# A change to a kernel

A Trainium2 kernel in Tile for eight cores. Each change is traced through the code before it is run; then its result is given, and at the end why.

## The inputs

From the reference program:

~~~python
kernel_name = 'mk_seq_postln_d1_jaxref_r8_f91312'
~~~

The reference program's inputs, by name, type and shape, before any split over the cores:

~~~text
L0_attn_X: bfloat16 [16, 512, 128]
L0_attn_Wq: bfloat16 [128, 128]
L0_attn_bq: bfloat16 [128]
L0_attn_Wk: bfloat16 [128, 128]
L0_attn_bk: bfloat16 [128]
L0_attn_Wv: bfloat16 [128, 128]
L0_attn_bv: bfloat16 [128]
L0_ffn_gate_weight: bfloat16 [8, 128]
L0_ffn_gate_bias: bfloat16 [8]
L0_ffn_up_weights: bfloat16 [8, 64, 128]
L0_ffn_down_weights: bfloat16 [8, 128, 64]
L0_ffn_shared_up_weight: bfloat16 [256, 128]
L0_ffn_shared_down_weight: bfloat16 [128, 256]
~~~

## The kernel

This version passes the check below.

~~~python
import math
import numpy as np
import ml_dtypes
import concourse.bass as bass
import concourse.tile as tile
from concourse import mybir
from concourse.libnrt import ArmIdentity, PhysicalAddress, get_dma_mask_from_physical
BF = mybir.dt.bfloat16
F32 = mybir.dt.float32
ACT = mybir.ActivationFunctionType
ALU = mybir.AluOpType
AX = mybir.AxisListType
NB = 2
S = 512
E = 128
EPS = 1e-5
def input_shard_spec():
    return {"L0_attn_X": (("core_a", "core_b", "hbm"), None, None)}
def _root_of(arm):
    chip = int(arm) // 8 * 8
    for k in range(chip, chip + 8):
        other = ArmIdentity(k, n=128)
        if other.logical % 8 == 0:
            return other.pa
    raise AssertionError
def kernel(tc, ins, outs):
    nc = tc.nc
    out = outs[0]
    X = ins["L0_attn_X"]
    ident = np.eye(E)
    center = np.eye(E) - 1.0 / E
    mask = np.where(np.arange(E)[:, None] > np.arange(E)[None, :], -1e30, 0.0)
    table = np.concatenate([ident, center, mask], axis=1).astype(ml_dtypes.bfloat16)
    table_d = nc.inline_tensor(table, name="consts_tbl")
    off = np.tile(-(np.arange(8) % 4) * 1e-30, (128, 1)).astype(np.float32)
    off_d = nc.inline_tensor(off, name="off_tbl")
    with (
        tc.tile_pool(name="const", bufs=1) as cp,
        tc.tile_pool(name="work", bufs=2) as wp,
        tc.tile_pool(name="gate", bufs=2) as gp,
        tc.tile_pool(name="psum", bufs=1, space=bass.MemoryType.PSUM) as pp,
    ):
        def ps(name, tag, bufs, shape=(128, 512), dt=F32):
            return pp.tile(list(shape), dt, name=name, tag=tag, bufs=bufs)
        x_sb = [cp.tile([128, 4, E], BF, name=f"x_sb{b}") for b in range(NB)]
        cst = cp.tile([128, 3 * E], BF, name="cst")
        wq = cp.tile([E, E], BF, name="wq")
        wk = cp.tile([E, E], BF, name="wk")
        wv = cp.tile([E, E], BF, name="wv")
        bk = cp.tile([E, 1], BF, name="bk")
        bv = cp.tile([E, 1], BF, name="bv")
        gw = cp.tile([8, E], BF, name="gw")
        gb = cp.tile([128, 8], BF, name="gb")
        offs = cp.tile([128, 8], F32, name="offs")
        up = cp.tile([128, 4, E], BF, name="up")
        dn = cp.tile([E, 8, 64], BF, name="dn")
        sup = cp.tile([128, 2, E], BF, name="sup")
        sdn = cp.tile([E, 256], BF, name="sdn")
        nc.sync.dma_start(out=x_sb[0][:], in_=X[0].rearrange("(p k) e -> p k e", k=4))
        nc.scalar.dma_start(out=cst[:], in_=table_d[:, :])
        nc.sync.dma_start(out=wq[:], in_=ins["L0_attn_Wq"][:, :])
        nc.scalar.dma_start(out=wk[:], in_=ins["L0_attn_Wk"][:, :])
        nc.sync.dma_start(out=x_sb[1][:], in_=X[1].rearrange("(p k) e -> p k e", k=4))
        nc.scalar.dma_start(out=wv[:], in_=ins["L0_attn_Wv"][:, :])
        nc.gpsimd.dma_start(out=bk[:], in_=ins["L0_attn_bk"][:].unsqueeze(1))
        nc.gpsimd.dma_start(out=bv[:], in_=ins["L0_attn_bv"][:].unsqueeze(1))
        nc.sync.dma_start(
            out=up[:],
            in_=ins["L0_ffn_up_weights"].rearrange("e i h -> (e i) h").rearrange("(p c) h -> p c h", c=4),
        )
        nc.sync.dma_start(
            out=sup[:], in_=ins["L0_ffn_shared_up_weight"].rearrange("(p c) h -> p c h", c=2)
        )
        nc.gpsimd.dma_start(out=gw[:], in_=ins["L0_ffn_gate_weight"][:, :])
        nc.gpsimd.dma_start(out=gb[:], in_=ins["L0_ffn_gate_bias"][:].partition_broadcast(128))
        nc.gpsimd.dma_start(out=offs[:], in_=off_d[:, :])
        nc.sync.dma_start(out=dn[:], in_=ins["L0_ffn_down_weights"].rearrange("e h i -> h e i"))
        nc.sync.dma_start(out=sdn[:], in_=ins["L0_ffn_shared_down_weight"][:, :])
        idn = cst[:, 0:E]
        cen = cst[:, E : 2 * E]
        msk = cst[:, 2 * E : 3 * E]
        ones1 = cp.tile([1, E], BF, name="ones1")
        onesE = cp.tile([E, 1], BF, name="onesE")
        nc.vector.memset(ones1[:], 1.0)
        nc.vector.memset(onesE[:], 1.0 / E)
        powers = {}
        for value in (-0.5, -0.25, 0.5):
            powers[value] = cp.tile([128, 1], F32, name=f"pow{len(powers)}")
            nc.vector.memset(powers[value][:], value)
        def power(value, shape):
            ap = powers[value][:]
            while len(ap.shape) < len(shape):
                ap = ap.unsqueeze(1)
            return ap.to_broadcast(shape)
        scale = 1.0 / math.sqrt(E)
        mm = nc.tensor.matmul
        xT = [cp.tile([E, S], BF, name=f"xT{b}") for b in range(NB)]
        def transpose_x(b):
            t = ps("xtp", "tp", 2, (128, 4, E), BF)
            for k in range(4):
                nc.tensor.transpose(t[:, k, :], x_sb[b][:, k, :], idn)
            nc.vector.tensor_copy(out=xT[b][:].rearrange("e (p k) -> e k p", k=4), in_=t[:])
        aT = cp.tile([E, E], BF, name="aT")
        cb = cp.tile([E, 1], F32, name="cb")
        wvc = cp.tile([E, E], BF, name="wvc")
        bvc = cp.tile([1, 4, E], BF, name="bvc")
        upT = cp.tile([E, 6, 128], BF, name="upT")
        gT = cp.tile([E, 8], BF, name="gT")
        dnc = cp.tile([128, 6, E], BF, name="dnc")
        def prep_qk():
            t = ps("w_ps", "tp", 2)
            mm(t[:, 0:E], lhsT=wk[:], rhs=wq[:], start=True, stop=True)
            mm(t[:, E : E + 1], lhsT=wq[:], rhs=bk[:], start=True, stop=True)
            nc.vector.tensor_scalar(aT[:], t[:, 0:E], scale, None, ALU.mult)
            nc.vector.tensor_scalar(cb[:], t[:, E : E + 1], scale, None, ALU.mult)
        def prep_v():
            t = ps("w_ps", "tp", 2)
            mm(t[:, 0:E], lhsT=wv[:], rhs=cen, start=True, stop=True)
            mm(t[0:1, E : 2 * E], lhsT=bv[:], rhs=cen, start=True, stop=True)
            nc.vector.tensor_copy(out=wvc[:], in_=t[:, 0:E])
            nc.vector.tensor_copy(
                out=bvc[:], in_=t[0:1, E : 2 * E].unsqueeze(1).to_broadcast([1, 4, E])
            )
        def prep_up():
            t = ps("u_ps", "tp", 2, (128, 4, E), BF)
            for c in range(4):
                nc.tensor.transpose(t[:, c, :], up[:, c, :], idn)
            nc.scalar.copy(upT[:, 0:4, :], t[:])
            t = ps("u_ps", "tp", 2, (128, 4, E), BF)
            for c in range(2):
                nc.tensor.transpose(t[:, c, :], sup[:, c, :], idn)
            nc.tensor.transpose(t[:, 2, 0:8], gw[:], cst[0:8, 0:8])
            nc.scalar.copy(upT[:, 4:6, :], t[:, 0:2, :])
            nc.scalar.copy(gT[:], t[:, 2, 0:8])
        def prep_down():
            t = ps("d_ps", "tp", 2, (128, 4, E))
            flat = dn[:].rearrange("h e i -> h (e i)")
            for c in range(4):
                mm(t[:, c, :], lhsT=flat[:, c::4], rhs=cen, start=True, stop=True)
            nc.scalar.copy(dnc[:, 0:4, :], t[:])
            t = ps("d_ps", "tp", 2, (128, 4, E))
            for c in range(2):
                mm(t[:, c, :], lhsT=sdn[:, c::2], rhs=cen, start=True, stop=True)
            nc.scalar.copy(dnc[:, 4:6, :], t[:, 0:2, :])
        hT = [cp.tile([E, S], BF, name=f"hT{b}") for b in range(NB)]
        stat = [cp.tile([128, 4, 9], F32, name=f"stat{b}") for b in range(NB)]
        def attention(b):
            t = ps("y_ps", "mm", 5)
            mm(t[:], lhsT=aT[:], rhs=xT[b][:], start=True, stop=True)
            yT = wp.tile([E, S], BF, name="yT")
            nc.scalar.activation(yT[:], t[:], ACT.Identity, bias=cb[:])
            v = ps("v_ps", "mm", 5, (128, 4, E))
            mm(v[:].rearrange("p k e -> p (k e)"), lhsT=ones1[:], rhs=bvc[:].rearrange("p k e -> p (k e)"), start=True, stop=False, skip_group_check=True)
            for j in range(4):
                mm(v[:, j, :], lhsT=xT[b][:, j * E : (j + 1) * E], rhs=wvc[:], start=False, stop=j == 3, skip_group_check=True)
            nm = wp.tile([128, 4], F32, name="nm")
            z = wp.tile([128, 4], F32, name="z")
            P = []
            for j in range(4):
                n = S - j * E
                s = ps("s_ps", "mm", 5)
                mm(s[:, 0:n], lhsT=yT[:, j * E : (j + 1) * E], rhs=xT[b][:, j * E :], start=True, stop=False)
                mm(s[:, 0:E], lhsT=idn, rhs=msk, start=False, stop=True)
                nc.vector.tensor_reduce(nm[:, j : j + 1], s[:, 0:n], AX.X, ALU.max, negate=True)
                p = wp.tile([128, n], BF, name=f"p{j}")
                nc.scalar.activation(p[:], s[:, 0:n], ACT.Exp, bias=nm[:, j : j + 1], accum_out=z[:, j : j + 1])
                P.append(p)
            rz = wp.tile([128, 4], F32, name="rz")
            nc.vector.reciprocal(rz[:], z[:])
            vz = wp.tile([128, 4, E], BF, name="vz")
            nc.vector.tensor_tensor(vz[:], v[:], rz[:].unsqueeze(2).to_broadcast([128, 4, E]), ALU.mult)
            h = ps("h_ps", "mm", 5)
            mm(h[:], lhsT=cen, rhs=xT[b][:], start=True, stop=False)
            for j in range(4):
                mm(h[:, j * E :], lhsT=vz[:, j, :], rhs=P[j][:], start=False, stop=j == 3)
            nc.vector.tensor_copy(out=hT[b][:], in_=h[:])
            hL = wp.tile([E, S], BF, name="hL")
            nc.vector.tensor_tensor(hL[:], h[:], hT[b][:], ALU.subtract)
            sq = wp.tile([E, S], BF, name="sq")
            nc.scalar.activation(sq[:], h[:], ACT.Square)
            g = ps("g_ps", "tp", 2, (128, 4, 9))
            for k in range(4):
                mm(g[:, k, 0:8], lhsT=hT[b][:, k::4], rhs=gT[:], start=True, stop=False)
                mm(g[:, k, 0:8], lhsT=hL[:, k::4], rhs=gT[:], start=False, stop=True)
            for k in range(4):
                mm(g[:, k, 8:9], lhsT=sq[:, k::4], rhs=onesE[:], start=True, stop=True)
            nc.vector.tensor_copy(out=stat[b][:], in_=g[:])
        cw = [cp.tile([128, 4, 8], BF, name=f"cw{b}") for b in range(NB)]
        sw = [cp.tile([128, 4, 1], BF, name=f"sw{b}") for b in range(NB)]
        eps2 = [cp.tile([128, 4], F32, name=f"eps2{b}") for b in range(NB)]
        def routing(b):
            T = 4
            var = stat[b][:, :, 8]
            eng = nc.vector
            def tile_(name, *shape):
                return gp.tile([128, T, *shape], F32, name=name)
            rstd = tile_("rstd", 1)
            ve = tile_("ve", 1)
            nc.vector.tensor_scalar(ve[:, :, 0], var, EPS, None, ALU.add)
            nc.gpsimd.tensor_tensor(rstd[:], ve[:], power(-0.5, [128, T, 1]), ALU.pow)
            nc.gpsimd.tensor_tensor(sw[b][:], ve[:], power(-0.25, [128, T, 1]), ALU.pow)
            nc.vector.tensor_scalar(eps2[b][:], ve[:, :, 0], EPS, None, ALU.mult)
            l = tile_("l", 8)
            eng.tensor_tensor(l[:], stat[b][:, :, 0:8], rstd[:].to_broadcast([128, T, 8]), ALU.mult)
            ex = tile_("ex", 8)
            nc.scalar.activation(ex[:], l[:], ACT.Exp, scale=-1.0)
            eng.tensor_scalar(ex[:], ex[:], 1.0, None, ALU.add)
            sc = tile_("sc", 8)
            nc.vector.reciprocal(sc[:], ex[:])
            sfc = tile_("sfc", 8)
            eng.tensor_tensor(sfc[:], sc[:], gb[:].unsqueeze(1).to_broadcast([128, T, 8]), ALU.add)
            pr = sfc[:].rearrange("p t (g a k) -> p t g a k", g=2, a=2)
            mx = tile_("mx", 2, 2)
            mn = tile_("mn", 2, 2)
            eng.tensor_tensor(mx[:], pr[:, :, :, :, 0], pr[:, :, :, :, 1], ALU.max)
            eng.tensor_tensor(mn[:], pr[:, :, :, :, 0], pr[:, :, :, :, 1], ALU.min)
            top = tile_("top", 2, 2)
            lo = tile_("lo", 2)
            lm = tile_("lm", 2)
            eng.tensor_tensor(top[:, :, 0, :], mx[:, :, :, 0], mx[:, :, :, 1], ALU.max)
            eng.tensor_tensor(lo[:], mx[:, :, :, 0], mx[:, :, :, 1], ALU.min)
            eng.tensor_tensor(lm[:], mn[:, :, :, 0], mn[:, :, :, 1], ALU.max)
            eng.tensor_tensor(top[:, :, 1, :], lo[:], lm[:], ALU.max)
            gs = tile_("gs", 2)
            eng.tensor_tensor(gs[:], top[:, :, 0, :], top[:, :, 1, :], ALU.add)
            gm = tile_("gm", 2)
            eng.tensor_tensor(gm[:, :, 0], gs[:, :, 0], gs[:, :, 1], ALU.is_ge)
            eng.tensor_tensor(gm[:, :, 1], gs[:, :, 0], gs[:, :, 1], ALU.is_lt)
            mk = tile_("mk", 2, 4)
            eng.tensor_tensor(
                mk[:], sfc[:].rearrange("p t (g a) -> p t g a", g=2),
                gm[:].unsqueeze(3).to_broadcast([128, T, 2, 4]), ALU.mult,
            )
            mkf = mk[:].rearrange("p t g a -> p t (g a)")
            eng.tensor_tensor(mkf, mkf, offs[:].unsqueeze(1).to_broadcast([128, T, 8]), ALU.add)
            ts = tile_("ts", 2, 2)
            eng.tensor_tensor(ts[:], top[:], gm[:].unsqueeze(2).to_broadcast([128, T, 2, 2]), ALU.mult)
            t12 = tile_("t12", 2)
            eng.tensor_tensor(t12[:], ts[:, :, :, 0], ts[:, :, :, 1], ALU.add)
            th = tile_("th", 1)
            nc.vector.scalar_tensor_tensor(th[:, :, 0], t12[:, :, 0], 0.0, t12[:, :, 1], ALU.min, ALU.max)
            eng.tensor_scalar(th[:], th[:], -1e-30, None, ALU.max)
            sel = tile_("sel", 8)
            eng.tensor_tensor(sel[:], mkf, th[:].to_broadcast([128, T, 8]), ALU.is_ge)
            eng.tensor_tensor(sel[:], sel[:], sc[:], ALU.mult)
            den = tile_("den", 1)
            nc.vector.tensor_reduce(den[:, :, 0], sel[:], AX.X, ALU.add)
            nc.vector.tensor_scalar(den[:], den[:], 1e-20, None, ALU.add)
            nc.vector.reciprocal(den[:], den[:])
            eng.tensor_tensor(den[:], den[:], rstd[:], ALU.mult)
            eng.tensor_tensor(sel[:], sel[:], den[:].to_broadcast([128, T, 8]), ALU.mult)
            nc.vector.tensor_scalar(sel[:], sel[:], 2.5, None, ALU.mult)
            nc.gpsimd.tensor_tensor(cw[b][:], sel[:], power(0.5, [128, T, 8]), ALU.pow)
        o_sb = [cp.tile([128, 4, E], BF, name=f"o_sb{b}") for b in range(NB)]
        def ffn(b):
            cwr = wp.tile([128, 4, 8, 16], BF, name="cwr")
            nc.gpsimd.tensor_copy(out=cwr[:], in_=cw[b][:].unsqueeze(3).to_broadcast([128, 4, 8, 16]))
            wr = ps("wr_ps", "wgt", 1)
            for k in range(4):
                mm(
                    wr[:, k * E : (k + 1) * E],
                    lhsT=cwr[:, k].rearrange("p e i -> p (e i)"), rhs=idn, start=True, stop=True,
                )
            wrs = wp.tile([128, S], BF, name="wrs")
            nc.scalar.copy(wrs[:].rearrange("p (t k) -> p k t", k=4), wr[:].rearrange("p (k t) -> p k t", k=4))
            ws = ps("wr_ps", "wgt", 1)
            for k in range(4):
                mm(ws[:, k * E : (k + 1) * E], lhsT=sw[b][:, k, :].to_broadcast([128, 128]), rhs=idn, start=True, stop=True)
            wss = wp.tile([128, S], BF, name="wss")
            nc.scalar.copy(wss[:].rearrange("p (t k) -> p k t", k=4), ws[:].rearrange("p (k t) -> p k t", k=4))
            zc = ps("zc", "mm", 5, (128, 4, E))
            for k in range(4):
                mm(zc[:, k, :], lhsT=hT[b][:, k::4], rhs=idn, start=k == 0, stop=False, skip_group_check=True)
            for c in range(6):
                u = ps("u2_ps", "mm", 5)
                mm(u[:], lhsT=upT[:, c, :], rhs=hT[b][:], start=True, stop=True)
                q = wp.tile([128, S], BF, name="q", bufs=3)
                nc.vector.scalar_tensor_tensor(q[:], u[:], 0.0, (wrs if c < 4 else wss)[:], ALU.max, ALU.mult)
                q2 = wp.tile([128, S], BF, name="q2", bufs=3)
                nc.scalar.activation(q2[:], q[:], ACT.Square)
                for k in range(4):
                    mm(zc[:, k, :], lhsT=q2[:, k::4], rhs=dnc[:, c, :], start=False, stop=c == 5, skip_group_check=True)
            v2 = wp.tile([128, 4], F32, name="v2")
            junk = wp.tile([128, E], BF, name="junk")
            for k in range(4):
                nc.scalar.activation(junk[:], zc[:, k, :], ACT.Square, scale=1.0 / math.sqrt(E), accum_out=v2[:, k : k + 1])
            r2 = wp.tile([128, 4], F32, name="r2")
            nc.vector.tensor_tensor(r2[:], v2[:], eps2[b][:], ALU.add)
            nc.gpsimd.tensor_tensor(r2[:], r2[:], power(-0.5, [128, 4]), ALU.pow)
            nc.vector.tensor_tensor(o_sb[b][:], zc[:], r2[:].unsqueeze(2).to_broadcast([128, 4, E]), ALU.mult)
        transpose_x(0)
        prep_qk()
        prep_v()
        transpose_x(1)
        prep_up()
        prep_down()
        attention(0)
        routing(0)
        attention(1)
        ffn(0)
        routing(1)
        ffn(1)
        recv = [[cp.tile([128, 4, E], BF, name=f"recv{r}_{b}") for b in range(NB)] for r in range(8)]
        shared = [recv[r][b][:] for r in range(1, 8) for b in range(NB)]
        outv = out.rearrange("(r b) (p k) e -> r b p k e", b=NB, k=4)
        with tc.collective(replica_groups=[list(range(8))], shared_outs=shared, sems=NB) as cc:
            for arm in tc.SwitchCoreId([mybir.EngineType.Pool, mybir.EngineType.SP], n=128):
                rank = arm.logical % 8
                root = _root_of(arm)
                if rank:
                    mask_ = get_dma_mask_from_physical(arm.pa.phys, root.phys)
                    for b in range(NB):
                        cc.remote_dma(
                            recv[rank][b][:], o_sb[b][:], remote_sem=cc.sems[b],
                            pid=root.pnc, routing_id=root.rid, dma_engine_mask=mask_,
                        )
                else:
                    cc.wait_entry_barrier(synchronizes=[])
                    for b in range(NB):
                        nc.sync.dma_start(out=outv[0, b], in_=o_sb[b][:])
                    for b in range(NB):
                        total = 0
                        chip = int(arm) // 8 * 8
                        for k in range(chip, chip + 8):
                            if k != int(arm):
                                total += bin(get_dma_mask_from_physical(k, root.phys)).count("1")
                        cc.wait_inc(cc.sems[b], total, acquire=[recv[r][b][:] for r in range(1, 8)])
                        for r in range(1, 8):
                            nc.sync.dma_start(out=outv[r, b], in_=recv[r][b][:])
~~~

## The check

Each version is built for the chip and then run in the instruction-level simulator with its race detector on. The run must end, and the outputs must be finite and agree with the reference within bounds. A version can fail by a data race, a semaphore race, a deadlock, NaN or inf, wrong values, a read of memory that it has not written, or a refusal by the build. The simulator fills memory that was never written with NaN and refuses most reads of bytes that still belong to an earlier tile. Tile gives a tile its slot at its first write; tiles of one tag take their slots in the order in which the code first writes them, while other ready work may be reordered; a deadlock over slots is found when the kernel is built.

## Change 1, to the kernel above

~~~diff
--- before.py
+++ after.py
@@ -1,6 +1,4 @@
 import math
-import numpy as np
-import ml_dtypes
 import concourse.bass as bass
 import concourse.tile as tile
 from concourse import mybir
@@ -27,13 +25,6 @@
     nc = tc.nc
     out = outs[0]
     X = ins["L0_attn_X"]
-    ident = np.eye(E)
-    center = np.eye(E) - 1.0 / E
-    mask = np.where(np.arange(E)[:, None] > np.arange(E)[None, :], -1e30, 0.0)
-    table = np.concatenate([ident, center, mask], axis=1).astype(ml_dtypes.bfloat16)
-    table_d = nc.inline_tensor(table, name="consts_tbl")
-    off = np.tile(-(np.arange(8) % 4) * 1e-30, (128, 1)).astype(np.float32)
-    off_d = nc.inline_tensor(off, name="off_tbl")
     with (
         tc.tile_pool(name="const", bufs=1) as cp,
         tc.tile_pool(name="work", bufs=2) as wp,
@@ -42,8 +33,23 @@
     ):
         def ps(name, tag, bufs, shape=(128, 512), dt=F32):
             return pp.tile(list(shape), dt, name=name, tag=tag, bufs=bufs)
+        idn = cp.tile([128, E], BF, name="idn")
+        cen = cp.tile([128, E], BF, name="cen")
+        msk = cp.tile([128, E], BF, name="msk")
+        ones = cp.tile([128, S], BF, name="ones")
+        onesE = cp.tile([E, 1], BF, name="onesE")
+        offs = cp.tile([128, 8], F32, name="offs")
+        nc.vector.memset(ones[:], 1.0)
+        nc.vector.memset(cen[:], -1.0 / E)
+        nc.vector.memset(msk[:], 0.0)
+        nc.vector.memset(onesE[:], 1.0 / E)
+        half = cp.tile([128, 1], F32, name="half")
+        nc.vector.memset(half[:], -0.5)
+        for a in range(4):
+            nc.vector.memset(offs[:, a::4], -a * 1e-30)
+        act_in = cp.tile([1, 1], F32, name="act_in")
+        nc.scalar.activation(act_in[:], half[0:1, :], ACT.Exp)
         x_sb = [cp.tile([128, 4, E], BF, name=f"x_sb{b}") for b in range(NB)]
-        cst = cp.tile([128, 3 * E], BF, name="cst")
         wq = cp.tile([E, E], BF, name="wq")
         wk = cp.tile([E, E], BF, name="wk")
         wv = cp.tile([E, E], BF, name="wv")
@@ -51,19 +57,16 @@
         bv = cp.tile([E, 1], BF, name="bv")
         gw = cp.tile([8, E], BF, name="gw")
         gb = cp.tile([128, 8], BF, name="gb")
-        offs = cp.tile([128, 8], F32, name="offs")
         up = cp.tile([128, 4, E], BF, name="up")
         dn = cp.tile([E, 8, 64], BF, name="dn")
         sup = cp.tile([128, 2, E], BF, name="sup")
         sdn = cp.tile([E, 256], BF, name="sdn")
         nc.sync.dma_start(out=x_sb[0][:], in_=X[0].rearrange("(p k) e -> p k e", k=4))
-        nc.scalar.dma_start(out=cst[:], in_=table_d[:, :])
-        nc.sync.dma_start(out=wq[:], in_=ins["L0_attn_Wq"][:, :])
-        nc.scalar.dma_start(out=wk[:], in_=ins["L0_attn_Wk"][:, :])
+        nc.scalar.dma_start(out=wq[:], in_=ins["L0_attn_Wq"][:, :])
+        nc.sync.dma_start(out=wk[:], in_=ins["L0_attn_Wk"][:, :])
         nc.sync.dma_start(out=x_sb[1][:], in_=X[1].rearrange("(p k) e -> p k e", k=4))
+        nc.scalar.dma_start(out=bk[:], in_=ins["L0_attn_bk"][:].unsqueeze(1))
         nc.scalar.dma_start(out=wv[:], in_=ins["L0_attn_Wv"][:, :])
-        nc.gpsimd.dma_start(out=bk[:], in_=ins["L0_attn_bk"][:].unsqueeze(1))
-        nc.gpsimd.dma_start(out=bv[:], in_=ins["L0_attn_bv"][:].unsqueeze(1))
         nc.sync.dma_start(
             out=up[:],
             in_=ins["L0_ffn_up_weights"].rearrange("e i h -> (e i) h").rearrange("(p c) h -> p c h", c=4),
@@ -71,41 +74,42 @@
         nc.sync.dma_start(
             out=sup[:], in_=ins["L0_ffn_shared_up_weight"].rearrange("(p c) h -> p c h", c=2)
         )
+        nc.sync.dma_start(out=dn[:], in_=ins["L0_ffn_down_weights"].rearrange("e h i -> h e i"))
+        nc.sync.dma_start(out=sdn[:], in_=ins["L0_ffn_shared_down_weight"][:, :])
+        nc.gpsimd.memset(idn[:], 0.0)
+        nc.gpsimd.affine_select(
+            out=idn[:], in_=idn[:], compare_op=ALU.not_equal, fill=1.0, base=0,
+            pattern=[[-1, E]], channel_multiplier=1,
+        )
+        nc.gpsimd.dma_start(out=bv[:], in_=ins["L0_attn_bv"][:].unsqueeze(1))
         nc.gpsimd.dma_start(out=gw[:], in_=ins["L0_ffn_gate_weight"][:, :])
         nc.gpsimd.dma_start(out=gb[:], in_=ins["L0_ffn_gate_bias"][:].partition_broadcast(128))
-        nc.gpsimd.dma_start(out=offs[:], in_=off_d[:, :])
-        nc.sync.dma_start(out=dn[:], in_=ins["L0_ffn_down_weights"].rearrange("e h i -> h e i"))
-        nc.sync.dma_start(out=sdn[:], in_=ins["L0_ffn_shared_down_weight"][:, :])
-        idn = cst[:, 0:E]
-        cen = cst[:, E : 2 * E]
-        msk = cst[:, 2 * E : 3 * E]
-        ones1 = cp.tile([1, E], BF, name="ones1")
-        onesE = cp.tile([E, 1], BF, name="onesE")
-        nc.vector.memset(ones1[:], 1.0)
-        nc.vector.memset(onesE[:], 1.0 / E)
-        powers = {}
-        for value in (-0.5, -0.25, 0.5):
-            powers[value] = cp.tile([128, 1], F32, name=f"pow{len(powers)}")
-            nc.vector.memset(powers[value][:], value)
-        def power(value, shape):
-            ap = powers[value][:]
-            while len(ap.shape) < len(shape):
-                ap = ap.unsqueeze(1)
-            return ap.to_broadcast(shape)
+        nc.gpsimd.affine_select(
+            out=msk[:], in_=msk[:], compare_op=ALU.is_ge, fill=-1e30, base=0,
+            pattern=[[1, E]], channel_multiplier=-1,
+        )
+        nc.gpsimd.affine_select(
+            out=cen[:], in_=cen[:], compare_op=ALU.not_equal, fill=1.0 - 1.0 / E, base=0,
+            pattern=[[-1, E]], channel_multiplier=1,
+        )
         scale = 1.0 / math.sqrt(E)
         mm = nc.tensor.matmul
+        def warm(n):
+            t = ps("warm", "zc", 2)
+            for _ in range(n):
+                mm(t[:], lhsT=ones[:, 0:E], rhs=ones[:], start=True, stop=True)
         xT = [cp.tile([E, S], BF, name=f"xT{b}") for b in range(NB)]
         def transpose_x(b):
             t = ps("xtp", "tp", 2, (128, 4, E), BF)
             for k in range(4):
-                nc.tensor.transpose(t[:, k, :], x_sb[b][:, k, :], idn)
-            nc.vector.tensor_copy(out=xT[b][:].rearrange("e (p k) -> e k p", k=4), in_=t[:])
+                nc.tensor.transpose(t[:, k, :], x_sb[b][:, k, :], idn[:])
+            nc.scalar.copy(xT[b][:].rearrange("e (p k) -> e k p", k=4), t[:])
         aT = cp.tile([E, E], BF, name="aT")
         cb = cp.tile([E, 1], F32, name="cb")
         wvc = cp.tile([E, E], BF, name="wvc")
         bvc = cp.tile([1, 4, E], BF, name="bvc")
         upT = cp.tile([E, 6, 128], BF, name="upT")
-        gT = cp.tile([E, 8], BF, name="gT")
+        gT = cp.tile([E, 8], F32, name="gT")
         dnc = cp.tile([128, 6, E], BF, name="dnc")
         def prep_qk():
             t = ps("w_ps", "tp", 2)
@@ -115,190 +119,196 @@
             nc.vector.tensor_scalar(cb[:], t[:, E : E + 1], scale, None, ALU.mult)
         def prep_v():
             t = ps("w_ps", "tp", 2)
-            mm(t[:, 0:E], lhsT=wv[:], rhs=cen, start=True, stop=True)
-            mm(t[0:1, E : 2 * E], lhsT=bv[:], rhs=cen, start=True, stop=True)
+            mm(t[:, 0:E], lhsT=wv[:], rhs=cen[:], start=True, stop=True)
+            mm(t[0:1, E : 2 * E], lhsT=bv[:], rhs=cen[:], start=True, stop=True)
             nc.vector.tensor_copy(out=wvc[:], in_=t[:, 0:E])
             nc.vector.tensor_copy(
                 out=bvc[:], in_=t[0:1, E : 2 * E].unsqueeze(1).to_broadcast([1, 4, E])
             )
         def prep_up():
-            t = ps("u_ps", "tp", 2, (128, 4, E), BF)
+            t = ps("u_ps", "tp", 2, (128, 8, E), BF)
             for c in range(4):
-                nc.tensor.transpose(t[:, c, :], up[:, c, :], idn)
-            nc.scalar.copy(upT[:, 0:4, :], t[:])
-            t = ps("u_ps", "tp", 2, (128, 4, E), BF)
+                nc.tensor.transpose(t[:, c, :], up[:, c, :], idn[:])
             for c in range(2):
-                nc.tensor.transpose(t[:, c, :], sup[:, c, :], idn)
-            nc.tensor.transpose(t[:, 2, 0:8], gw[:], cst[0:8, 0:8])
-            nc.scalar.copy(upT[:, 4:6, :], t[:, 0:2, :])
-            nc.scalar.copy(gT[:], t[:, 2, 0:8])
+                nc.tensor.transpose(t[:, 4 + c, :], sup[:, c, :], idn[:])
+            nc.tensor.transpose(t[:, 6, 0:8], gw[:], idn[0:8, 0:8])
+            nc.scalar.copy(upT[:], t[:, 0:6, :])
+            nc.vector.tensor_copy(out=gT[:], in_=t[:, 6, 0:8])
         def prep_down():
             t = ps("d_ps", "tp", 2, (128, 4, E))
             flat = dn[:].rearrange("h e i -> h (e i)")
             for c in range(4):
-                mm(t[:, c, :], lhsT=flat[:, c::4], rhs=cen, start=True, stop=True)
+                mm(t[:, c, :], lhsT=flat[:, c::4], rhs=cen[:], start=True, stop=True)
             nc.scalar.copy(dnc[:, 0:4, :], t[:])
             t = ps("d_ps", "tp", 2, (128, 4, E))
             for c in range(2):
-                mm(t[:, c, :], lhsT=sdn[:, c::2], rhs=cen, start=True, stop=True)
+                mm(t[:, c, :], lhsT=sdn[:, c::2], rhs=cen[:], start=True, stop=True)
             nc.scalar.copy(dnc[:, 4:6, :], t[:, 0:2, :])
-        hT = [cp.tile([E, S], BF, name=f"hT{b}") for b in range(NB)]
-        stat = [cp.tile([128, 4, 9], F32, name=f"stat{b}") for b in range(NB)]
+        hT = [cp.tile([E, 4, 128], BF, name=f"hT{b}") for b in range(NB)]
+        gate_ps = [None] * NB
         def attention(b):
-            t = ps("y_ps", "mm", 5)
+            t = ps("y_ps", "mm", 4)
             mm(t[:], lhsT=aT[:], rhs=xT[b][:], start=True, stop=True)
             yT = wp.tile([E, S], BF, name="yT")
             nc.scalar.activation(yT[:], t[:], ACT.Identity, bias=cb[:])
-            v = ps("v_ps", "mm", 5, (128, 4, E))
-            mm(v[:].rearrange("p k e -> p (k e)"), lhsT=ones1[:], rhs=bvc[:].rearrange("p k e -> p (k e)"), start=True, stop=False, skip_group_check=True)
-            for j in range(4):
-                mm(v[:, j, :], lhsT=xT[b][:, j * E : (j + 1) * E], rhs=wvc[:], start=False, stop=j == 3, skip_group_check=True)
             nm = wp.tile([128, 4], F32, name="nm")
             z = wp.tile([128, 4], F32, name="z")
             P = []
             for j in range(4):
                 n = S - j * E
-                s = ps("s_ps", "mm", 5)
+                s = ps("s_ps", "mm", 4)
                 mm(s[:, 0:n], lhsT=yT[:, j * E : (j + 1) * E], rhs=xT[b][:, j * E :], start=True, stop=False)
-                mm(s[:, 0:E], lhsT=idn, rhs=msk, start=False, stop=True)
+                mm(s[:, 0:E], lhsT=idn[:], rhs=msk[:], start=False, stop=True)
                 nc.vector.tensor_reduce(nm[:, j : j + 1], s[:, 0:n], AX.X, ALU.max, negate=True)
                 p = wp.tile([128, n], BF, name=f"p{j}")
                 nc.scalar.activation(p[:], s[:, 0:n], ACT.Exp, bias=nm[:, j : j + 1], accum_out=z[:, j : j + 1])
                 P.append(p)
+            v = ps("v_ps", "mm", 4, (128, 4, E))
+            mm(v[:].rearrange("p k e -> p (k e)"), lhsT=ones[0:1, 0:E], rhs=bvc[:].rearrange("p k e -> p (k e)"), start=True, stop=False, skip_group_check=True)
+            for j in range(4):
+                mm(v[:, j, :], lhsT=xT[b][:, j * E : (j + 1) * E], rhs=wvc[:], start=False, stop=j == 3, skip_group_check=True)
             rz = wp.tile([128, 4], F32, name="rz")
             nc.vector.reciprocal(rz[:], z[:])
             vz = wp.tile([128, 4, E], BF, name="vz")
             nc.vector.tensor_tensor(vz[:], v[:], rz[:].unsqueeze(2).to_broadcast([128, 4, E]), ALU.mult)
-            h = ps("h_ps", "mm", 5)
-            mm(h[:], lhsT=cen, rhs=xT[b][:], start=True, stop=False)
+            h = ps("h_ps", "mm", 4)
+            mm(h[:], lhsT=cen[:], rhs=xT[b][:], start=True, stop=False)
             for j in range(4):
                 mm(h[:, j * E :], lhsT=vz[:, j, :], rhs=P[j][:], start=False, stop=j == 3)
-            nc.vector.tensor_copy(out=hT[b][:], in_=h[:])
-            hL = wp.tile([E, S], BF, name="hL")
-            nc.vector.tensor_tensor(hL[:], h[:], hT[b][:], ALU.subtract)
-            sq = wp.tile([E, S], BF, name="sq")
-            nc.scalar.activation(sq[:], h[:], ACT.Square)
+            hv = h[:].rearrange("e (p k) -> e k p", k=4)
+            sq = wp.tile([E, 4, 128], BF, name="sq")
+            nc.scalar.activation(sq[:], hv, ACT.Square)
+            nc.vector.tensor_copy(out=hT[b][:], in_=hv)
+            h32 = wp.tile([E, 4, 128], F32, name="h32")
+            nc.scalar.copy(h32[:], hv)
             g = ps("g_ps", "tp", 2, (128, 4, 9))
             for k in range(4):
-                mm(g[:, k, 0:8], lhsT=hT[b][:, k::4], rhs=gT[:], start=True, stop=False)
-                mm(g[:, k, 0:8], lhsT=hL[:, k::4], rhs=gT[:], start=False, stop=True)
-            for k in range(4):
-                mm(g[:, k, 8:9], lhsT=sq[:, k::4], rhs=onesE[:], start=True, stop=True)
-            nc.vector.tensor_copy(out=stat[b][:], in_=g[:])
-        cw = [cp.tile([128, 4, 8], BF, name=f"cw{b}") for b in range(NB)]
-        sw = [cp.tile([128, 4, 1], BF, name=f"sw{b}") for b in range(NB)]
+                mm(g[:, k, 8:9], lhsT=sq[:, k, :], rhs=onesE[:], start=True, stop=True)
+            for k in range(4):
+                mm(g[:, k, 0:8], lhsT=h32[:, k, :], rhs=gT[:], start=True, stop=True)
+            gate_ps[b] = g
+        hs = [cp.tile([128, 4, E], BF, name=f"hs{b}") for b in range(NB)]
         eps2 = [cp.tile([128, 4], F32, name=f"eps2{b}") for b in range(NB)]
+        cwr = [cp.tile([128, 4, 8, 16], BF, name=f"cwr{b}") for b in range(NB)]
+        selw = [cp.tile([128, 4, 9], F32, name=f"selw{b}") for b in range(NB)]
+        for b in range(NB):
+            nc.gpsimd.memset(selw[b][:, :, 8:9], 1e-20)
         def routing(b):
             T = 4
-            var = stat[b][:, :, 8]
-            eng = nc.vector
-            def tile_(name, *shape):
-                return gp.tile([128, T, *shape], F32, name=name)
+            tt = nc.vector.tensor_tensor
+            def tile_(name, *shape, dt=F32):
+                return gp.tile([128, T, *shape], dt, name=name)
+            g = gate_ps[b]
             rstd = tile_("rstd", 1)
             ve = tile_("ve", 1)
-            nc.vector.tensor_scalar(ve[:, :, 0], var, EPS, None, ALU.add)
-            nc.gpsimd.tensor_tensor(rstd[:], ve[:], power(-0.5, [128, T, 1]), ALU.pow)
-            nc.gpsimd.tensor_tensor(sw[b][:], ve[:], power(-0.25, [128, T, 1]), ALU.pow)
-            nc.vector.tensor_scalar(eps2[b][:], ve[:, :, 0], EPS, None, ALU.mult)
+            std = tile_("std", 1, dt=BF)
+            nc.vector.tensor_scalar(ve[:], g[:, :, 8:9], EPS, None, ALU.add)
+            nc.gpsimd.tensor_tensor(rstd[:], ve[:], half[:].unsqueeze(1).to_broadcast([128, T, 1]), ALU.pow)
+            nc.gpsimd.tensor_tensor(std[:], ve[:], rstd[:], ALU.mult)
+            nc.gpsimd.tensor_tensor(eps2[b][:], ve[:, :, 0], ve[:, :, 0], ALU.mult)
+            nc.gpsimd.tensor_scalar(eps2[b][:], eps2[b][:], EPS, None, ALU.mult)
+            ws = ps("ws_ps", "tp", 2, (128, 4, E))
+            for k in range(4):
+                mm(ws[:, k, :], lhsT=std[:, k, :].to_broadcast([128, 128]), rhs=idn[:], start=True, stop=True)
+            tt(hs[b][:], hT[b][:], ws[:], ALU.mult)
             l = tile_("l", 8)
-            eng.tensor_tensor(l[:], stat[b][:, :, 0:8], rstd[:].to_broadcast([128, T, 8]), ALU.mult)
+            tt(l[:], g[:, :, 0:8], rstd[:].to_broadcast([128, T, 8]), ALU.mult)
             ex = tile_("ex", 8)
             nc.scalar.activation(ex[:], l[:], ACT.Exp, scale=-1.0)
-            eng.tensor_scalar(ex[:], ex[:], 1.0, None, ALU.add)
+            nc.vector.tensor_scalar(ex[:], ex[:], 1.0, None, ALU.add)
             sc = tile_("sc", 8)
             nc.vector.reciprocal(sc[:], ex[:])
             sfc = tile_("sfc", 8)
-            eng.tensor_tensor(sfc[:], sc[:], gb[:].unsqueeze(1).to_broadcast([128, T, 8]), ALU.add)
+            tt(sfc[:], sc[:], gb[:].unsqueeze(1).to_broadcast([128, T, 8]), ALU.add)
             pr = sfc[:].rearrange("p t (g a k) -> p t g a k", g=2, a=2)
-            mx = tile_("mx", 2, 2)
-            mn = tile_("mn", 2, 2)
-            eng.tensor_tensor(mx[:], pr[:, :, :, :, 0], pr[:, :, :, :, 1], ALU.max)
-            eng.tensor_tensor(mn[:], pr[:, :, :, :, 0], pr[:, :, :, :, 1], ALU.min)
-            top = tile_("top", 2, 2)
-            lo = tile_("lo", 2)
-            lm = tile_("lm", 2)
-            eng.tensor_tensor(top[:, :, 0, :], mx[:, :, :, 0], mx[:, :, :, 1], ALU.max)
-            eng.tensor_tensor(lo[:], mx[:, :, :, 0], mx[:, :, :, 1], ALU.min)
-            eng.tensor_tensor(lm[:], mn[:, :, :, 0], mn[:, :, :, 1], ALU.max)
-            eng.tensor_tensor(top[:, :, 1, :], lo[:], lm[:], ALU.max)
+            pm = tile_("pm", 2, 2)
+            pa = tile_("pa", 2, 2)
+            tt(pm[:], pr[:, :, :, :, 0], pr[:, :, :, :, 1], ALU.max)
+            tt(pa[:], pr[:, :, :, :, 0], pr[:, :, :, :, 1], ALU.add)
             gs = tile_("gs", 2)
-            eng.tensor_tensor(gs[:], top[:, :, 0, :], top[:, :, 1, :], ALU.add)
-            gm = tile_("gm", 2)
-            eng.tensor_tensor(gm[:, :, 0], gs[:, :, 0], gs[:, :, 1], ALU.is_ge)
-            eng.tensor_tensor(gm[:, :, 1], gs[:, :, 0], gs[:, :, 1], ALU.is_lt)
+            ms = tile_("ms", 2)
+            tt(ms[:], pm[:, :, :, 0], pm[:, :, :, 1], ALU.add)
+            tt(gs[:], pa[:, :, :, 0], pa[:, :, :, 1], ALU.max)
+            tt(gs[:], gs[:], ms[:], ALU.max)
+            d = tile_("d", 2)
+            tt(d[:, :, 0], gs[:, :, 0], gs[:, :, 1], ALU.is_ge)
+            tt(d[:, :, 1], gs[:, :, 0], gs[:, :, 1], ALU.is_lt)
             mk = tile_("mk", 2, 4)
-            eng.tensor_tensor(
-                mk[:], sfc[:].rearrange("p t (g a) -> p t g a", g=2),
-                gm[:].unsqueeze(3).to_broadcast([128, T, 2, 4]), ALU.mult,
-            )
+            tt(mk[:], sfc[:].rearrange("p t (g a) -> p t g a", g=2), d[:].unsqueeze(3).to_broadcast([128, T, 2, 4]), ALU.mult)
             mkf = mk[:].rearrange("p t g a -> p t (g a)")
-            eng.tensor_tensor(mkf, mkf, offs[:].unsqueeze(1).to_broadcast([128, T, 8]), ALU.add)
-            ts = tile_("ts", 2, 2)
-            eng.tensor_tensor(ts[:], top[:], gm[:].unsqueeze(2).to_broadcast([128, T, 2, 2]), ALU.mult)
-            t12 = tile_("t12", 2)
-            eng.tensor_tensor(t12[:], ts[:, :, :, 0], ts[:, :, :, 1], ALU.add)
-            th = tile_("th", 1)
-            nc.vector.scalar_tensor_tensor(th[:, :, 0], t12[:, :, 0], 0.0, t12[:, :, 1], ALU.min, ALU.max)
-            eng.tensor_scalar(th[:], th[:], -1e-30, None, ALU.max)
+            tt(mkf, mkf, offs[:].unsqueeze(1).to_broadcast([128, T, 8]), ALU.add)
+            top = tile_("top", 8)
+            for k in range(T):
+                nc.vector.max(out=top[:, k, :], in_=mkf[:, k, :])
             sel = tile_("sel", 8)
-            eng.tensor_tensor(sel[:], mkf, th[:].to_broadcast([128, T, 8]), ALU.is_ge)
-            eng.tensor_tensor(sel[:], sel[:], sc[:], ALU.mult)
+            tt(sel[:], mkf, top[:, :, 1:2].to_broadcast([128, T, 8]), ALU.is_ge)
+            w = selw[b]
+            tt(w[:, :, 0:8], sel[:], sc[:], ALU.mult)
             den = tile_("den", 1)
-            nc.vector.tensor_reduce(den[:, :, 0], sel[:], AX.X, ALU.add)
-            nc.vector.tensor_scalar(den[:], den[:], 1e-20, None, ALU.add)
+            nc.vector.tensor_reduce(den[:, :, 0], w[:], AX.X, ALU.add)
+            nc.vector.tensor_scalar(den[:], den[:], 0.4, None, ALU.mult)
             nc.vector.reciprocal(den[:], den[:])
-            eng.tensor_tensor(den[:], den[:], rstd[:], ALU.mult)
-            eng.tensor_tensor(sel[:], sel[:], den[:].to_broadcast([128, T, 8]), ALU.mult)
-            nc.vector.tensor_scalar(sel[:], sel[:], 2.5, None, ALU.mult)
-            nc.gpsimd.tensor_tensor(cw[b][:], sel[:], power(0.5, [128, T, 8]), ALU.pow)
+            cw = tile_("cw", 8, dt=BF)
+            tt(cw[:], w[:, :, 0:8], den[:].to_broadcast([128, T, 8]), ALU.mult)
+            nc.gpsimd.tensor_copy(out=cwr[b][:], in_=cw[:].unsqueeze(3).to_broadcast([128, 4, 8, 16]))
         o_sb = [cp.tile([128, 4, E], BF, name=f"o_sb{b}") for b in range(NB)]
+        rr = [cp.tile([128, 6, S], BF, name=f"rr{b}") for b in range(NB)]
+        def ffn_up(b):
+            for i, c in enumerate((4, 5, 0, 1, 2, 3)):
+                u = ps("u_ps", "mm", 4)
+                mm(u[:], lhsT=upT[:, c, :], rhs=hT[b][:].rearrange("e k p -> e (k p)"), start=True, stop=True)
+                if i % 2 == 0:
+                    r = wp.tile([128, 2, S], BF, name="r", bufs=3)
+                nc.scalar.activation(r[:, i % 2, :], u[:], ACT.Relu)
+                if c in (0, 1):
+                    nc.gpsimd.tensor_tensor(rr[b][:, c, :], r[:, i % 2, :], r[:, i % 2, :], ALU.mult)
+                elif i % 2:
+                    nc.vector.tensor_tensor(rr[b][:, c - 1 : c + 1, :], r[:], r[:], ALU.mult)
         def ffn(b):
-            cwr = wp.tile([128, 4, 8, 16], BF, name="cwr")
-            nc.gpsimd.tensor_copy(out=cwr[:], in_=cw[b][:].unsqueeze(3).to_broadcast([128, 4, 8, 16]))
-            wr = ps("wr_ps", "wgt", 1)
+            wr = ps("wr_ps", "tp", 2)
             for k in range(4):
                 mm(
                     wr[:, k * E : (k + 1) * E],
-                    lhsT=cwr[:, k].rearrange("p e i -> p (e i)"), rhs=idn, start=True, stop=True,
+                    lhsT=cwr[b][:, k].rearrange("p e i -> p (e i)"), rhs=idn[:], start=True, stop=True,
                 )
             wrs = wp.tile([128, S], BF, name="wrs")
-            nc.scalar.copy(wrs[:].rearrange("p (t k) -> p k t", k=4), wr[:].rearrange("p (k t) -> p k t", k=4))
-            ws = ps("wr_ps", "wgt", 1)
-            for k in range(4):
-                mm(ws[:, k * E : (k + 1) * E], lhsT=sw[b][:, k, :].to_broadcast([128, 128]), rhs=idn, start=True, stop=True)
-            wss = wp.tile([128, S], BF, name="wss")
-            nc.scalar.copy(wss[:].rearrange("p (t k) -> p k t", k=4), ws[:].rearrange("p (k t) -> p k t", k=4))
-            zc = ps("zc", "mm", 5, (128, 4, E))
-            for k in range(4):
-                mm(zc[:, k, :], lhsT=hT[b][:, k::4], rhs=idn, start=k == 0, stop=False, skip_group_check=True)
-            for c in range(6):
-                u = ps("u2_ps", "mm", 5)
-                mm(u[:], lhsT=upT[:, c, :], rhs=hT[b][:], start=True, stop=True)
-                q = wp.tile([128, S], BF, name="q", bufs=3)
-                nc.vector.scalar_tensor_tensor(q[:], u[:], 0.0, (wrs if c < 4 else wss)[:], ALU.max, ALU.mult)
-                q2 = wp.tile([128, S], BF, name="q2", bufs=3)
-                nc.scalar.activation(q2[:], q[:], ACT.Square)
+            nc.scalar.copy(wrs[:], wr[:])
+            zc = ps("zc", "zc", 2, (128, 4, E))
+            for k in range(4):
+                mm(zc[:, k, :], lhsT=hs[b][:, k, :], rhs=idn[:], start=k == 0, stop=False, skip_group_check=True)
+            for c in (4, 5):
                 for k in range(4):
-                    mm(zc[:, k, :], lhsT=q2[:, k::4], rhs=dnc[:, c, :], start=False, stop=c == 5, skip_group_check=True)
+                    mm(zc[:, k, :], lhsT=rr[b][:, c, k * E : (k + 1) * E], rhs=dnc[:, c, :], start=False, stop=False, skip_group_check=True)
+            for c in (0, 2):
+                rw = wp.tile([128, 2, S], BF, name="rw")
+                nc.vector.tensor_tensor(rw[:], rr[b][:, c : c + 2, :], wrs[:].unsqueeze(1).to_broadcast([128, 2, S]), ALU.mult)
+                for i in range(2):
+                    for k in range(4):
+                        mm(zc[:, k, :], lhsT=rw[:, i, k * E : (k + 1) * E], rhs=dnc[:, c + i, :], start=False, stop=c + i == 3, skip_group_check=True)
             v2 = wp.tile([128, 4], F32, name="v2")
             junk = wp.tile([128, E], BF, name="junk")
             for k in range(4):
                 nc.scalar.activation(junk[:], zc[:, k, :], ACT.Square, scale=1.0 / math.sqrt(E), accum_out=v2[:, k : k + 1])
             r2 = wp.tile([128, 4], F32, name="r2")
-            nc.vector.tensor_tensor(r2[:], v2[:], eps2[b][:], ALU.add)
-            nc.gpsimd.tensor_tensor(r2[:], r2[:], power(-0.5, [128, 4]), ALU.pow)
-            nc.vector.tensor_tensor(o_sb[b][:], zc[:], r2[:].unsqueeze(2).to_broadcast([128, 4, E]), ALU.mult)
+            nc.gpsimd.tensor_tensor(v2[:], v2[:], eps2[b][:], ALU.add)
+            nc.gpsimd.tensor_tensor(r2[:], v2[:], half[:].to_broadcast([128, 4]), ALU.pow)
+            nc.vector.tensor_tensor(o_sb[b][:, 0:2], zc[:, 0:2], r2[:, 0:2].unsqueeze(2).to_broadcast([128, 2, E]), ALU.mult)
+            for k in (2, 3):
+                nc.scalar.activation(o_sb[b][:, k], zc[:, k], ACT.Copy, scale=r2[:, k : k + 1])
+        warm(9)
         transpose_x(0)
         prep_qk()
+        transpose_x(1)
         prep_v()
-        transpose_x(1)
+        attention(0)
         prep_up()
-        prep_down()
-        attention(0)
         routing(0)
         attention(1)
+        prep_down()
+        ffn_up(0)
         ffn(0)
         routing(1)
+        ffn_up(1)
         ffn(1)
         recv = [[cp.tile([128, 4, E], BF, name=f"recv{r}_{b}") for b in range(NB)] for r in range(8)]
         shared = [recv[r][b][:] for r in range(1, 8) for b in range(NB)]
~~~

### Trace

1. Hunks, in the diff's order.
 - The inline tables go. `idn`, `cen`, `msk`, `ones`, `onesE`, `offs`, `half` become const tiles filled by memset and `affine_select`; `act_in` is new.
 - DMA issue moves among the queues of Sync, Scalar and GpSimd.
 - `warm` is new, on tag `zc` with 2 slots. `transpose_x` evacuates on ScalarE.
 - `gT` becomes F32. `prep_up` uses one PSUM tile of (128, 8, E) BF.
 - `attention`: tag `mm` falls from 5 to 4, `v` moves after the score loop, `hT` becomes [E, 4, 128], and an F32 copy `h32` feeds the gate matmul. `g` stays in PSUM through `gate_ps[b]`.
 - `routing`: `std`, `hs`, `ws`, a new top-2 through `nc.vector.max`, and `selw` with a ninth column.
 - `ffn_up` is split out with `rr`; `ffn` uses `hs`, `rr`, `rw`.
 - The call order changes: `warm(9)`, `transpose_x(0)`, `prep_qk`, `transpose_x(1)`, `prep_v`, `attention(0)`, `prep_up`, `routing(0)`, `attention(1)`, `prep_down`, and then the FFN calls.

2. Constants. In `idn` the affine value is p - i: where it is non-zero the zero stays, and on the diagonal the fill is 1.0. In `cen` the diagonal is 127/128 and the rest -1/128, both exact in bf16. In `msk` the value is i - p: at or above 0 the zero stays, and p > i gets -1e30, as the old table had. `offs[:, a::4]` covers columns a and a+4 for a = 0..3, so all 8 columns are written. Each fill reads bytes that a memset wrote earlier in the code. The constants hold.

3. PSUM space. Tags `tp` 2, `mm` 4 and `zc` 2 make 8 banks. The tile in `prep_up` is 8 × 128 × 2 = 2048 bytes, one bank. The `wgt` tag is gone. The total fits exactly.

4. Slots of `tp`. First writes in order are xtp0, w_qk, xtp1, w_v, g0, u_ps, ws0, g1, d, d, wr0, ws1, wr1. Does holding g0 past `ws0` block? From a free pool, g0 holds one slot and u_ps, then ws0, use the other. Even if ws0 had to take g0's slot, g0's last reader is `tt(l[:], g[:, :, 0:8], ...)`, which needs `rstd` and not `ws`, so other ready work can run ahead of `hs`. g1 likewise holds one slot while d, d, wr0 and ws1 use the other. No cycle arises from these lines.

5. Who writes each operand of `attention(0)` before its first read? `aT` and `cb` come from `prep_qk`, `wvc` and `bvc` from `prep_v`, `xT[0]` from `transpose_x(0)`, and `onesE`, `idn`, `msk`, `cen` from the top. One operand remains: `mm(g[:, k, 0:8], lhsT=h32[:, k, :], rhs=gT[:], start=True, stop=True)`.
 The only line that writes `gT` is `nc.vector.tensor_copy(out=gT[:], in_=t[:, 6, 0:8])`, inside `prep_up`.

6. Is `prep_up` reached before that read? The call list has `prep_v()`, `attention(0)`, `prep_up()`. These are plain Python calls, so the four gate matmuls of batch 0, k = 0, 1, 2, 3, are recorded before any write of `gT`. In the old list `prep_up()` stood before `attention(0)`, which closed this. The new list has lost that order.

7. Could the scheduler mend it by running the copy first? Dependences are taken from access history in code order. With the read first, the later copy is a write after read and must follow the matmul; reordering of independent work does not turn it into the producer. `gT` is in a `bufs=1` pool, under its own name, with no memset or DMA to it. The tile gets its slot at its first write, so at the read it has no written bytes at all. The finding stands on every core and every schedule: batch 0's gate matmul reads `gT` unwritten. Batch 1 reads it after `prep_up` and is sound.

8. `upT` and `dnc`, the other moved preparations. `upT` is first read in `ffn_up(0)`, after `prep_up`; `dnc` in `ffn(0)`, after `prep_down`. Both writers precede their readers.

9. Arithmetic of the new scaling. The old `zc` was h + rstd·relu²·weight, with eps EPS·ve. Multiplying by std = ve·rstd gives h·std + relu²·weight and eps EPS·ve², which are `hs`, the unscaled `rr` and the new `eps2`. The 0.4 factor inverts to 2.5, and column 8 of `selw` supplies 1e-20. The scaling agrees.

10. Routing top-2. The sum of the two largest of four is the maximum of pair sum 0, pair sum 1 and the sum of the pair maxima, as `pa`, `ms` and `gs` compute. `nc.vector.max` takes 8 values and writes 8, and index 1 is the threshold.

11. `rr`. For i = 0, 1 the pair is c = 4, 5 and VectorE writes 4:6. For i = 2, 3, GpSimd writes 0 and 1 from SBUF `r`. For i = 4, 5, VectorE writes 2:4. All six rows are written before `ffn` reads them. The (k p) order of `hT`, `wrs` and `rr` agrees.

12. PSUM readers. `h` is read by ScalarE and VectorE, and `zc` by both in the final scaling; Tile serialises two engines on one bank of one tensor. GpSimd operands in the new lines (`ve`, `rstd`, `v2`, `r`, `cw` among them) are all in SBUF. The remote DMA and its waits are unchanged.

13. Weighing. The read of `gT` in `attention(0)` before `prep_up` is certain on every schedule, and it precedes anything computed from it. NaN in the gate scores would only be its consequence. The forecast is a failure as a read of memory that was never written, at batch 0's gate matmul or when that read is processed in building.

Verdict before the run: it reads memory that it has not written, or goes out of bounds (chance of passing: 3 in 100).

### Result

The version read memory that it had not written, or went out of bounds.

~~~text
concourse.bass_interp.WorkerFailure: Worker process crashed during simulation: 1 (exit code 1), 2 (exit code 1), 3 (exit code 1), 4 (exit code 1), 5 (exit code 1), 6 (exit code 1), 7 (exit code 1), 8 (exit code 1)
Worker 1 raised RuntimeError: Attempt to read data for sbuf tensor gT_167 (id: 34) accessed memory that's uninitialized
(The other workers' errors are in this exception's `raised`, and on stderr.)
~~~

## Trying a fix

Steps 5 to 7 of the trace found this fault. The message's `gT_167` is the const tile `gT`, read unwritten by batch 0's gate matmul in `attention(0)`; all eight workers exited because every core records that same order. `prep_up()` must precede the read.

~~~diff
--- before.py
+++ after.py
@@ -301,6 +301,6 @@
         transpose_x(1)
         prep_v()
+        prep_up()
         attention(0)
-        prep_up()
         routing(0)
         attention(1)
~~~

The copy into `gT` is now recorded before both batches' gate matmuls, so each waits for it. PSUM stays at 8 banks. In tag `tp` the order becomes w_v, u_ps, g0, ws0, g1: u_ps is released by its two copies, and g0 and ws0 fit the 2 slots, so no slot cycle appears. `up`, `sup` and `gw` depend only on loads. What remains is a value or build fault in the rewritten routing or FFN that the first error hid. Chance of passing: 88 in 100.

The patched version passed the check.

The run confirms that, with `prep_up()` first, `gT` is written before batch 0's gate matmuls, and that the rest of the change meets the check in the simulator; the patched version was not run on a chip. The patch cures the fault. It gives up the change's placing of all of `prep_up()` after `attention(0)`. Moving only the `gw` transpose and the `gT` copy earlier would be another place to mend.

## Why change 1 failed

Tile draws its edges from access history in code order. A copy recorded after the matmuls that read its output is a write after read, so it cannot run first as their producer. With the copy recorded first, the pair is a read after write that Tile synchronises.

The original kernel was protected by that same order: its call list had `prep_up()` before `attention(0)`.

The fault would matter on a chip as well: nothing in the code writes `gT` before the read, so batch 0's gate scores and expert selection would come from leftover SBUF bytes.

The trace in hindsight. Steps 5 to 7 decided it: sole writer of `gT`, call order, and why scheduling cannot reverse the pair. Recounted, and holding: four gate matmuls that read `gT` per batch, one write, eight PSUM banks (2 + 4 + 2), 2048 bytes for the `prep_up` tile, all six rows of `rr`. Some lists are incomplete without effect: step 5 leaves out `ones`, which `attention(0)` also reads and a memset at the top writes, and step 1's "and then the FFN calls" passes over `routing(1)`.

The failing version reached simulation, so the slot question of step 4 is settled for its build. The patched version writes `u_ps` before g0 in tag `tp`, and it was built without a slot deadlock too. The failing run also settles step 13's alternative, since the read was refused in simulation. The patched version keeps the scaling, routing and `rr` lines of steps 9 to 11 unchanged, and with them it meets the check.

To carry over. When a change reorders calls to preparation helpers, list every tile each helper writes and confirm that its first reader, including ones buried late in another helper, is still called afterwards, since Tile takes dependences in code order.
